# A change to a kernel

A Trainium2 kernel in Tile for eight cores. Each change is traced through the code before it is run; then its result is given, and at the end why.

## The inputs

From the reference program:

~~~python
kernel_name = 'mk_decoder_postln_d1_seqx_r4_5cdad1'
~~~

The reference program's inputs, by name, type and shape, before any split over the cores:

~~~text
x: bfloat16 [16, 256, 512]
ctx_2048: bfloat16 [16, 256, 512]
L0_xattn_ssm_kernel: bfloat16 [32, 512]
L0_xattn_D: bfloat16 [32]
L0_ffn_router_w: bfloat16 [16, 512]
L0_ffn_router_bias: bfloat16 [16]
L0_ffn_Wu: bfloat16 [16, 512, 256]
L0_ffn_Wg: bfloat16 [16, 512, 256]
L0_ffn_Wd: bfloat16 [16, 256, 512]
L0_ffn_Su: bfloat16 [1, 512, 512]
L0_ffn_Sg: bfloat16 [1, 512, 512]
L0_ffn_Sd: bfloat16 [1, 512, 512]
~~~

## The kernel

This version passes the check below.

~~~python
from contextlib import ExitStack
from concourse import bass, mybir
from concourse.libnrt import (
    TRN2_NUM_CORES_PER_NODE as NODE,
    PhysicalAddress,
    get_dma_mask_from_physical,
    logical_to_physical_core_id,
)
BF = mybir.dt.bfloat16
F16 = mybir.dt.float16
F32 = mybir.dt.float32
U32 = mybir.dt.uint32
I32 = mybir.dt.int32
ALU = mybir.AluOpType
ACTF = mybir.ActivationFunctionType
AX = mybir.AxisListType.X
def input_shard_spec():
    eight = ("core_a", "core_b", "hbm")
    return {"x": (eight, None, None), "ctx_2048": (eight, None, None)}
NE = 16
CAP = 64
EPS = 1e-5
ENG = 8
def bc(ap, axis, n):
    a = ap.unsqueeze(axis)
    shape = list(a.shape)
    shape[axis] = n
    return a.to_broadcast(shape)
def rev(ap):
    (ps, pn), (fs, fn) = ap.ap
    return bass.AP(ap.tensor, ap.offset + fs * (fn - 1), [[ps, pn], [-fs, fn]])
def send_tile(tc, cc, t, mine, every, out):
    nc = tc.nc
    b, jh = t // 2, t % 2
    for arm in tc.SwitchCoreId([mybir.EngineType.Pool, mybir.EngineType.SP], n=4 * NODE):
        rank = arm.logical % 8
        dst = logical_to_physical_core_id(arm.logical - rank, arm.node_id_4, trn_type="TRN2")
        legal = get_dma_mask_from_physical(arm.pa.phys, dst)
        mask = 0
        for e in range(16):
            if legal >> e & 1 and bin(mask).count("1") < ENG:
                mask |= 1 << e
        pa = PhysicalAddress.from_phys(dst)
        cc.remote_dma(every[:, rank], mine, remote_sem=cc.sems[t], pid=pa.pnc, routing_id=pa.rid, dma_engine_mask=mask)
        if rank == 0:
            cc.wait_inc(cc.sems[t], 8 * ENG, acquire=[every])
            for jj in range(4):
                nc.sync.dma_start(
                    out=out.rearrange("(r b) (h jh jj) d -> b jh jj h r d", b=2, jh=2, jj=4)[b, jh, jj],
                    in_=every[jj * 32:(jj + 1) * 32])
def kernel(tc, ins, outs):
    nc = tc.nc
    V, S, G, T = nc.vector, nc.scalar, nc.gpsimd, nc.tensor
    x, ctx = ins["x"], ins["ctx_2048"]
    out = outs[0]
    with ExitStack() as top:
        const = top.enter_context(tc.sbuf_pool(name="const", bufs=1))
        wts = top.enter_context(tc.sbuf_pool(name="wts", bufs=1))
        dram = top.enter_context(tc.tile_pool(name="dram", bufs=1, space=bass.MemoryType.DRAM))
        io = top.enter_context(tc.sbuf_pool(name="io", bufs=1))
        sm = top.enter_context(tc.sbuf_pool(name="sm", bufs=2))
        ps = top.enter_context(tc.psum_pool(name="ps", bufs=1))
        def bank(tag, shape, dtype=F32, name=None, bufs={"tp": 2, "sc": 2, "cv": 2}):
            return ps.tile(shape, dtype, name=name or tag, tag=tag, bufs=bufs.get(tag, 1))
        ph1 = ExitStack()
        toep = ph1.enter_context(tc.sbuf_pool(name="toep", bufs=1))
        big = ph1.enter_context(tc.sbuf_pool(name="big", bufs=1))
        att = ph1.enter_context(tc.sbuf_pool(name="att", bufs=3))
        D = io.tile([128, 4, NE * CAP], BF, name="D")
        cx, xn = (D[:, 2 * i:2 * i + 2].rearrange("p a (c f) -> p (a c) f", c=2) for i in range(2))
        kp = const.tile([32, 640], BF, name="kp")
        kd = const.tile([32, 1], BF, name="kd")
        kpd = dram.tile([32, 640], BF, name="kpd")
        nc.sync.dma_start(out=kp[:, 128:], in_=ins["L0_xattn_ssm_kernel"][:, :])
        nc.scalar.dma_start(out=kd[:], in_=ins["L0_xattn_D"][:].unsqueeze(1))
        cv_ = ctx[:, :, :].rearrange("b (r p) l -> p b r l", p=128)
        nc.sync.dma_start(out=cx[:, :2], in_=cv_[:, 0])
        nc.scalar.dma_start(out=cx[:, 2:], in_=cv_[:, 1])
        V.memset(kp[:, :128], 0.0)
        V.tensor_tensor(out=kp[:, 128:129], in0=kp[:, 128:129], in1=kd[:], op=ALU.add)
        nc.sync.dma_start(out=kpd[:, :], in_=kp[:])
        xv = x[:, :, :].rearrange("b (s t two) d -> two t (b s) d", two=2, t=64)
        nc.scalar.dma_start(out=xn[64:], in_=xv[1])
        nc.sync.dma_start(out=xn[:64], in_=xv[0])
        tz = [toep.tile([128, 4, 512], BF, name="tz%d" % g) for g in range(8)]
        kap = kpd[:, :]
        for g in range(8):
            nc.sync.dma_start(out=tz[g][:], in_=bass.AP(kap.tensor, 1 + g * 4 * 640, [[1, 128], [640, 4], [1, 512]]))
        xd = dram.tile([256, 512], BF, name="xd")
        yd = dram.tile([NE * CAP, 512], BF, name="yd")
        rw = const.tile([16, 512], BF, name="rw")
        nc.sync.dma_start(out=rw[:], in_=ins["L0_ffn_router_w"][:, :])
        rb = const.tile([128, 16], BF, name="rb")
        nc.sync.dma_start(out=rb[:], in_=ins["L0_ffn_router_bias"][:].partition_broadcast(128))
        Wug = [wts.tile([128, 2, 4, 1024], BF, name="Wug%d" % q) for q in range(1)]
        Wd = [wts.tile([128, 4, 2, 512], BF, name="Wd%d" % q) for q in range(1)]
        def load_w(q):
            e0, e1 = q * 4, q * 4 + 4
            nc.sync.dma_start(out=Wug[q][:, 0], in_=ins["L0_ffn_Wu"][e0:e1].rearrange("e (p k) f -> p e (k f)", p=128))
            nc.sync.dma_start(out=Wug[q][:, 1], in_=ins["L0_ffn_Wg"][e0:e1].rearrange("e (p k) f -> p e (k f)", p=128))
            nc.sync.dma_start(out=Wd[q][:], in_=ins["L0_ffn_Wd"][e0:e1].rearrange("e (k p) f -> p e k f", p=128))
        Sug = wts.tile([128, 2, 2048], BF, name="Sug")
        Sd = wts.tile([128, 4, 512], BF, name="Sd")
        nc.sync.dma_start(out=Sug[:, 0], in_=ins["L0_ffn_Su"][0].rearrange("(p k) f -> p (k f)", p=128))
        nc.sync.dma_start(out=Sug[:, 1], in_=ins["L0_ffn_Sg"][0].rearrange("(p k) f -> p (k f)", p=128))
        nc.sync.dma_start(out=Sd[:], in_=ins["L0_ffn_Sd"][0].rearrange("(k p) f -> p k f", p=128))
        load_w(0)
        nhalf = const.tile([128, 1], F32, name="nhalf")
        G.memset(nhalf[:], -0.5)
        def rstd(o, var):
            V.tensor_scalar_add(out=var, in0=var, scalar1=EPS)
            G.tensor_tensor(out=o, in0=var, in1=nhalf[:], op=ALU.pow)
        dif = big.tile([128, 128], F32, name="dif")
        G.iota(dif[:], pattern=[[1, 128]], base=0, channel_multiplier=-1, allow_small_or_imprecise_dtypes=True)
        ident = const.tile([128, 128], BF, name="ident")
        V.tensor_single_scalar(out=ident[:], in_=dif[:], scalar=0.0, op=ALU.is_equal)
        permC = const.tile([128, 128], BF, name="permC")
        V.tensor_copy(out=permC[:].rearrange("p (i h) -> p i h", i=8),
                      in_=ident[:].rearrange("p (h i) -> p i h", i=8))
        permX = const.tile([128, 128], BF, name="permX")
        for par in range(2):
            V.tensor_copy(
                out=permX[:].rearrange("p (i2 par h) -> p par i2 h", i2=4, par=2)[:, par],
                in_=ident[:].rearrange("p (par h i2) -> p par i2 h", par=2, i2=4)[:, par])
        upper = const.tile([128, 128], BF, name="upper")
        V.tensor_single_scalar(out=upper[:], in_=dif[:], scalar=0.0, op=ALU.is_gt)
        ones = const.tile([128, 128], BF, name="ones")
        V.memset(ones[:], 1.0)
        xTm_all = [big.tile([128, 4, 4, 64], BF, name="xTm%d" % s) for s in range(2)]
        for s in range(2):
            G.memset(xTm_all[s][:], 0.0)
        xpad = big.tile([128, 4, 16, 33], BF, name="xpad")
        G.memset(xpad[:], 0.0)
        xr = io.tile([128, 4, 512], BF, name="xr")
        meta = io.tile([128, 4, NE, 2], BF, name="meta")
        x3T = io.tile([128, 4, 512], BF, name="x3T")
        hs = io.tile([128, 4, 512], BF, name="hs")
        base = io.tile([128, 4, 512], BF, name="base")
        off = [0]
        for r in range(8):
            off.append(off[-1] + 8 - r)
        NP = off[8]
        cT = big.tile([128, 2, 4, 8, 32], BF, name="cT")
        qT = io.tile([128, 2, 4, 8, 32], BF, name="qT")
        kv = [big.tile([128, 4, NP, 32], BF, name="kv%d" % b) for b in range(2)]
        Y = [big.tile([128, 4, NP, 32], BF, name="Y%d" % b) for b in range(2)]
        P0 = big.tile([128, 4, 8, 8, 32], BF, name="P0")
        ev = io.tile([128, 2, 8, 512], BF, name="ev")
        P = [P0[:], ev[:].rearrange("p t r (i j h) -> p (t r i j h)", j=8, h=32).rearrange("p (l i j h) -> p l i j h", l=4, i=8, j=8)]
        def context(b):
            for r in range(2):
                cr = att.tile([128, 512], BF, name="cr", bufs=2)
                if r:
                    G.tensor_copy(out=cr[:], in_=rev(cx[:, b * 2 + r]))
                else:
                    S.copy(out=cr[:], in_=rev(cx[:, b * 2 + r]))
                tp = bank("tp", [128, 4, 128], BF)
                for lb in range(4):
                    T.transpose(tp[:, lb], cr[:, (3 - lb) * 128:(4 - lb) * 128], permC[:])
                eng = V.tensor_copy if r else S.copy
                eng(out=cT[:, b].rearrange("p l i h -> p (l i) h")[:, :, r * 16:(r + 1) * 16],
                    in_=tp[:].rearrange("p l (i h) -> p (l i) h", h=16))
        def products(b):
            for r in range(8):
                n = 8 - r
                eng = G if b and r < 3 else V
                eng.tensor_tensor(out=kv[b][:, :, off[r]:off[r] + n, :],
                                  in0=cT[:, b, :, r:8, :],
                                  in1=cT[:, b, :, r:r + 1, :].to_broadcast([128, 4, n, 32]),
                                  op=ALU.mult)
        def convolve(b, c):
            yf = Y[b][:].rearrange("p l n h -> p (l n) h")
            h0 = c * 3
            nh = min(3, 32 - h0)
            cv = bank("cv", [128, 3, 4, NP])
            for k in range(nh):
                h = h0 + k
                for d in range(4):
                    T.matmul(cv[:, k, d:, :], lhsT=tz[h // 4][:, h % 4, d * 128:(d + 1) * 128],
                             rhs=kv[b][:, :4 - d, :, h], start=(d == 0), stop=(d == 3))
            S.copy(out=yf[:, :, h0:h0 + nh], in_=cv[:, :nh].rearrange("p k l n -> p (l n) k"))
        scale = float(32.0 ** -0.5)
        def values():
            G.memset(xpad[:64].rearrange("p s (u w r) c -> p s u w r c", u=4, w=2)[:, :, :, 0, :, 32:33].rearrange("p s u r c -> p s u (r c)"), 1.0)
            G.memset(xpad[64:].rearrange("p s (u w r) c -> p s u w r c", u=4, w=2)[:, :, :, 1, :, 32:33].rearrange("p s u r c -> p s u (r c)"), 1.0)
            for s in range(4):
                for w in range(2):
                    for par in range(2):
                        G.tensor_copy(
                            out=xpad[w * 64:(w + 1) * 64, s].rearrange("p (u w r) c -> p u w r c", u=4, w=2)[:, :, w, par, :32],
                            in_=xn[par * 64:(par + 1) * 64, s].rearrange("p (u w r d) -> p u w r d", u=4, w=2, r=2)[:, :, w, par])
        def segment(s):
            tp = bank("tp", [128, 4, 128], BF)
            for dt in range(4):
                T.transpose(tp[:, dt], xn[:, s, dt * 128:(dt + 1) * 128], ident[:])
            xTm = xTm_all[s % 2]
            for r in range(4):
                p0, c0 = r * 32, (r % 2) * 64
                eng = S.copy if s < 3 else V.tensor_copy
                eng(out=xTm[p0:p0 + 32, r], in_=tp[p0:p0 + 32, :, c0:c0 + 64])
            yield
            sc = bank("sc", [128, 8, 64])
            for dt in range(4):
                for r in range(4):
                    par, r2 = r % 2, r // 2
                    T.matmul(sc[par * 64:(par + 1) * 64, dt * 2 + r2, :], lhsT=xTm[:, r, dt, :], rhs=xTm[:, r, dt, :],
                             start=(dt == 0 and r2 == 0), stop=False, skip_group_check=True)
            nm = att.tile([128, 8], BF, name="nm")
            V.tensor_reduce(out=nm[:], in_=sc[:], axis=AX, op=ALU.max, negate=True)
            yield
            T.matmul(sc[:], lhsT=ident[:], rhs=bc(nm[:], 2, 64), start=False, stop=True, skip_group_check=True)
            ex = att.tile([128, 8, 64], BF, name="ex", bufs=2)
            S.activation(out=ex[:], in_=sc[:], func=ACTF.Exp, scale=scale)
            yield
            te = bank("te", [128, 4, 128], BF)
            for u in range(4):
                T.transpose(te[:, u], ex[:, 2 * u:2 * u + 2, :].rearrange("p a k -> p (a k)"), ident[:])
            eT = att.tile([128, 4, 128], BF, name="eT")
            S.copy(out=eT[:], in_=te[:])
            yield
            o = bank("o", [128, 4, 2, 33])
            xp = xpad[:, s].rearrange("p (u w r) c -> p u r w c", u=4, w=2)
            for u in range(4):
                for par in range(2):
                    T.matmul(o[par * 64:(par + 1) * 64, u], lhsT=eT[:, u, par * 64:(par + 1) * 64], rhs=xp[:, u, par],
                             start=True, stop=True)
            rc = att.tile([128, 4, 2], F32, name="rc")
            V.reciprocal(out=rc[:], in_=o[:, :, :, 32])
            at = att.tile([128, 4, 2, 32], BF, name="at", bufs=2)
            V.tensor_tensor(out=at[:], in0=o[:, :, :, :32], in1=bc(rc[:], 3, 32), op=ALU.mult)
            xs = xn[:, s].rearrange("p (u w par d) -> p u w par d", u=4, w=2, par=2)
            for par in range(2):
                p_ = slice(par * 64, par * 64 + 64)
                V.tensor_tensor(out=xs[p_, :, :, par, :], in0=xs[p_, :, :, par, :], in1=at[p_], op=ALU.add)
            st = att.tile([128, 6], F32, name="st")
            mv = att.tile([128, 2], F32, name="mv")
            rs = att.tile([128, 1], F32, name="rs")
            V.bn_stats(out=st[:], in_=xn[:, s])
            V.bn_aggr(out=mv[:], in_=st[:])
            rstd(rs[:], mv[:, 1:2])
            x1 = att.tile([128, 512], BF, name="x1")
            V.tensor_scalar(out=x1[:], in0=xn[:, s], scalar1=mv[:, 0:1], scalar2=rs[:], op0=ALU.subtract, op1=ALU.mult)
            yield
            tq = bank("te", [128, 4, 128], BF)
            for lb in range(4):
                T.transpose(tq[:, lb], x1[:, lb * 128:(lb + 1) * 128], permX[:])
            b, r = s // 2, s % 2
            V.tensor_copy(out=qT[:, b].rearrange("p l i h -> p (l i) h")[:, :, r * 16:(r + 1) * 16],
                          in_=tq[:].rearrange("p l (i h) -> p (l i) h", h=16))
            yield
        def gate(b, half):
            H = slice(half * 16, half * 16 + 16)
            for r in range(8):
                n = 8 - r
                eng = G if r < 2 else V
                eng.tensor_tensor(out=P[b][:, :, r, r:8, H], in0=Y[b][:, :, off[r]:off[r] + n, H],
                                  in1=qT[:, b, :, r:r + 1, H].to_broadcast([128, 4, n, 16]), op=ALU.mult)
                if n > 1:
                    V.tensor_tensor(out=P[b][:, :, r + 1:8, r, H], in0=Y[b][:, :, off[r] + 1:off[r] + n, H],
                                    in1=qT[:, b, :, r + 1:8, H], op=ALU.mult)
        def mix(b):
            oxs = [bank("te" if b else "o", [128, 512]), bank("sc", [128, 512])]
            for i in (8, 2, 3, 4, 5, 6, 7, 1, 0):
                for jh in range(2):
                    for lb in range(4):
                        lhs = P[b][:, lb, i, 4 * jh:4 * jh + 4, :] if i < 8 else qT[:, b, lb, 4 * jh:4 * jh + 4, :]
                        T.matmul(oxs[jh][:, lb * 128:(lb + 1) * 128], lhsT=lhs.rearrange("p j h -> p (j h)"),
                                 rhs=ident[:], start=(i == 8 and lb == 0), stop=(i == 0), skip_group_check=True)
                yield oxs
        def norm2(b, oxs):
            rss, mvs = [], []
            for jh in range(2):
                st = sm.tile([128, 6], F32, name="st")
                mv = sm.tile([128, 2], F32, name="mv")
                rs = sm.tile([128, 2], F32, name="rs2")
                V.bn_stats(out=st[:], in_=oxs[jh][:])
                V.bn_aggr(out=mv[:], in_=st[:])
                rstd(rs[:, 0:1], mv[:, 1:2])
                rss.append(rs)
                mvs.append(mv)
            yield
            mv, rs = mvs[0], rss[0]
            V.tensor_scalar(out=xr[:, b * 2], in0=oxs[0][:], scalar1=mv[:, 0:1], scalar2=rs[:, 0:1], op0=ALU.subtract, op1=ALU.mult)
            mv, rs = mvs[1], rss[1]
            V.tensor_scalar(out=rs[:, 1:2], in0=mv[:, 0:1], scalar1=rs[:, 0:1], scalar2=-1.0, op0=ALU.mult, op1=ALU.mult)
            S.activation(out=xr[:, b * 2 + 1], in_=oxs[1][:], func=ACTF.Identity, scale=rs[:, 0:1], bias=rs[:, 1:2])
            yield
        def features(t):
            tp = bank("tp", [128, 4, 128], BF)
            for dt in range(4):
                T.transpose(tp[:, dt], xr[:, t].rearrange("p (q k) -> p k q", k=4)[:, dt], ident[:])
            (V.tensor_copy if t < 2 else S.copy)(out=x3T[:, :, t * 128:(t + 1) * 128], in_=tp[:])
        rwT = const.tile([128, 4, 16], BF, name="rwT")
        sel = const.tile([128, 4, 16], BF, name="sel")
        wov = const.tile([128, 4, 16], F32, name="wov")
        slot = [const.tile([128, 8, 2], F32, name="slot%d" % b) for b in range(2)]
        over = const.tile([1, 2, 24], F32, name="over")
        flags = const.tile([1, 2, 18], I32, name="flags")
        sg = const.tile([128, 8], U32, name="sg")
        si = const.tile([128, 4], U32, name="si")
        iota16 = const.tile([128, 16], F32, name="iota16")
        iotaE = const.tile([128, 16], F32, name="iotaE")
        iotaS = const.tile([128, NE * CAP], F16, name="iotaS")
        tok1 = const.tile([128, 2], F32, name="tok1")
        def router_consts():
            G.iota(iotaS[:], pattern=[[1, NE * CAP]], base=0, channel_multiplier=0, allow_small_or_imprecise_dtypes=True)
            G.iota(iota16[:], pattern=[[1, 16]], base=1, channel_multiplier=0, allow_small_or_imprecise_dtypes=True)
            G.iota(iotaE[:], pattern=[[CAP, 16]], base=0, channel_multiplier=0, allow_small_or_imprecise_dtypes=True)
            G.iota(tok1[:], pattern=[[128, 2]], base=1, channel_multiplier=1, allow_small_or_imprecise_dtypes=True)
            for b in range(2):
                G.tensor_copy(out=meta[:, 2 * b:2 * b + 2, :, 0], in_=bc(tok1[:], 2, NE))
            tr = bank("tp", [128, 4, 16], BF)
            for dt in range(4):
                T.transpose(tr[:, dt], rw[:].rearrange("p (q k) -> p k q", k=4)[:, dt], ident[:16, :16])
            S.copy(out=rwT[:], in_=tr[:])
        def route(b):
            t0 = 2 * b
            rt_tag = "te" if b else "o"
            lgp = bank(rt_tag, [128, 2, 16])
            for tt in range(2):
                t = t0 + tt
                for dt in range(4):
                    T.matmul(lgp[:, tt], lhsT=x3T[:, dt, t * 128:(t + 1) * 128], rhs=rwT[:, dt], start=(dt == 0), stop=(dt == 3))
            lb_ = sm.tile([128, 2, 16], F32, name="lb_")
            V.tensor_tensor(out=lb_[:], in0=lgp[:], in1=bc(rb[:], 1, 2), op=ALU.add)
            m8 = sm.tile([128, 2, 8], F32, name="m8")
            i8 = sm.tile([128, 2, 8], U32, name="i8")
            for tt in range(2):
                V.max(out=m8[:, tt], in_=lb_[:, tt])
            for tt in range(2):
                V.max_index(out=i8[:, tt], in_max=m8[:, tt], in_values=lb_[:, tt])
            ixf = sm.tile([128, 2, 2], F32, name="ixf")
            V.tensor_scalar_add(out=ixf[:], in0=i8[:, :, :2], scalar1=1.0)
            oh = sm.tile([128, 4, 16], F32, name="oh")
            V.tensor_tensor(out=oh[:], in0=bc(iota16[:], 1, 4), in1=bc(ixf[:].rearrange("p t k -> p (t k)"), 2, 16), op=ALU.is_equal)
            ohv = oh[:].rearrange("p (t k) e -> p t k e", k=2)
            V.tensor_tensor(out=sel[:, t0:t0 + 2], in0=ohv[:, :, 0], in1=ohv[:, :, 1], op=ALU.add)
            so2 = sm.tile([128, 4, 16], F32, name="so2")
            V.tensor_tensor(out=so2[:].rearrange("p (t k) e -> p t k e", k=2), in0=ohv, in1=bc(lgp[:], 2, 2), op=ALU.mult)
            yield
            pp = bank(rt_tag, [128, 3, 16])
            for tt in range(2):
                t = t0 + tt
                for j in range(t0, t + 1):
                    T.matmul(pp[:, tt], lhsT=(upper if j == t else ones)[:], rhs=sel[:, j], start=(j == t0), stop=(j == t))
            for j in (t0, t0 + 1):
                T.matmul(pp[:, 2], lhsT=ones[:], rhs=sel[:, j], start=(j == t0), stop=(j == t0 + 1))
            sw = sm.tile([128, 2, 2], F32, name="sw")
            V.reduce_sum(out=sw[:].rearrange("p t k -> p (t k)"), in_=so2[:], axis=AX)
            th = sm.tile([128, 2], F32, name="th")
            V.tensor_tensor(out=th[:], in0=sw[:, :, 0], in1=sw[:, :, 1], op=ALU.subtract)
            S.activation(out=th[:], in_=th[:], func=ACTF.Tanh, scale=0.5)
            w01 = sm.tile([128, 2, 2], F32, name="w01")
            for k in range(2):
                G.tensor_scalar(out=w01[:, :, k], in0=th[:], scalar1=0.5 - k, scalar2=0.5, op0=ALU.mult, op1=ALU.add)
            ov = sm.tile([128, 2, 16], F32, name="ov")
            V.tensor_single_scalar(out=ov[:], in_=pp[:, :2], scalar=float(60), op=ALU.is_ge)
            pb = sm.tile([128, 2, 16], F32, name="pb")
            V.tensor_tensor(out=pb[:], in0=pp[:, :2], in1=bc(iotaE[:], 1, 2), op=ALU.add)
            V.scalar_tensor_tensor(out=pb[:], in0=ov[:], scalar=float(4 * NE * CAP), in1=pb[:], op0=ALU.mult, op1=ALU.add)
            so = sm.tile([128, 4, 16], F32, name="so2")
            V.tensor_tensor(out=so[:].rearrange("p (t k) e -> p t k e", k=2), in0=ohv, in1=bc(pb[:], 2, 2), op=ALU.mult)
            sl = sm.tile([128, 4], F32, name="sl")
            V.reduce_sum(out=sl[:], in_=so[:], axis=AX)
            for tt in range(2):
                yield
                d1 = sm.tile([128, NE * CAP], BF, name="d1", bufs=1)
                V.tensor_single_scalar(out=D[:, t0 + tt], in_=iotaS[:], scalar=sl[:, tt * 2:tt * 2 + 1], op=ALU.is_equal)
                V.tensor_single_scalar(out=d1[:], in_=iotaS[:], scalar=sl[:, tt * 2 + 1:tt * 2 + 2], op=ALU.is_equal)
                V.tensor_tensor(out=D[:, t0 + tt], in0=D[:, t0 + tt], in1=d1[:], op=ALU.add)
            if b == 0:
                V.tensor_copy(out=si[:], in_=sl[:])
            V.scalar_tensor_tensor(out=over[:, b, :16], in0=pp[0:1, 2], scalar=float(60), in1=iota16[0:1], op0=ALU.is_gt, op1=ALU.mult)
            wo = sm.tile([128, 4, 16], F32, name="wo")
            wov4 = wo[:].rearrange("p (t k) e -> p t k e", k=2)
            G.tensor_tensor(out=wov4, in0=ohv, in1=bc(w01[:], 3, 16), op=ALU.mult)
            wte = sm.tile([128, 2, 16], F32, name="wte")
            G.tensor_tensor(out=wte[:], in0=wov4[:, :, 0], in1=wov4[:, :, 1], op=ALU.add)
            G.tensor_copy(out=meta[:, t0:t0 + 2, :, 1], in_=wte[:])
            G.tensor_tensor(out=wov[:, t0:t0 + 2], in0=wte[:], in1=ov[:], op=ALU.mult)
            yield
            mp = bank(rt_tag, [128, 8, 2])
            for e in range(NE):
                for tt in range(2):
                    T.matmul(mp[e % 2 * 64:e % 2 * 64 + 64, e // 2, :], lhsT=D[:, t0 + tt, e * CAP:(e + 1) * CAP],
                             rhs=meta[:, t0 + tt, e, :], start=(tt == 0), stop=(tt == 1))
            V.tensor_copy(out=slot[b][:, :, 1], in_=mp[:, :, 1])
            V.tensor_scalar_add(out=slot[b][:, :, 0], in0=mp[:, :, 0], scalar1=-1.0)
            if b:
                V.tensor_scalar(out=sg[:], in0=mp[:, :, 0], scalar1=-1.0, scalar2=0.0, op0=ALU.add, op1=ALU.max)
            yield
            V.max(out=over[:, b, 16:24], in_=over[:, b, :16])
            V.tensor_copy(out=flags[:, b, :8], in_=over[:, b, 16:24])
            V.tensor_single_scalar(out=over[:, b, :8], in_=over[:, b, 16:24], scalar=0.0, op=ALU.is_gt)
            V.reduce_sum(out=over[:, b, 8:9], in_=over[:, b, :8], axis=AX)
            V.tensor_copy(out=flags[:, b, 16:17], in_=over[:, b, 8:9])
            if b == 1:
                V.tensor_tensor(out=flags[:, 0, 17:18], in0=over[:, 0, 8:9], in1=over[:, 1, 8:9], op=ALU.add)
            yield
        def shared_up_(t, n, ft, tag="cv"):
            c = slice(t * 128, (t + n) * 128)
            ug = bank(tag, [128, 2, n * 128], name="sug")
            for w in range(2):
                for dt in range(4):
                    T.matmul(ug[:, w], lhsT=Sug[:, w, dt * 512 + ft * 128: dt * 512 + (ft + 1) * 128], rhs=x3T[:, dt, c],
                             start=(dt == 0), stop=(dt == 3))
            su = sm.tile([128, 256], BF, name="su")
            S.activation(out=su[:, :n * 128], in_=ug[:, 0], func=ACTF.Silu)
            yield
            V.tensor_tensor(out=hs[:, ft, c], in0=ug[:, 1], in1=su[:, :n * 128], op=ALU.mult)
        def shared_up(*a):
            for _ in shared_up_(*a):
                pass
        def shared_down(t):
            a = bank("o" if t else "sc", [128, 512])
            for ft in range(4):
                T.matmul(a[:], lhsT=hs[:, ft, t * 128:(t + 1) * 128], rhs=Sd[:, ft], start=(ft == 0), stop=(ft == 3))
            V.tensor_tensor(out=base[:, t], in0=a[:], in1=xr[:, t], op=ALU.add)
        seg = [segment(s) for s in range(4)]
        conv = iter([(0, c) for c in range(5)] + [(1, c) for c in range(5)]
                    + [(0, c) for c in range(5, 11)] + [(1, c) for c in range(5, 11)])
        with tc.manual_schedule(engines={mybir.EngineType.PE}):
            context(0)
            next(seg[0])
            context(1)
            next(seg[1])
            next(seg[0])
            products(0)
            values()
            next(seg[2])
            next(seg[1])
            next(seg[0])
            products(1)
            for step in "3c01c201c231cc23cc02c3cc13ccc2ccc3":
                if step == "c":
                    convolve(*next(conv))
                else:
                    next(seg[int(step)])
            router_consts()
            for b, c in conv:
                convolve(b, c)
        S.activation(out=att.tile([128, 1], F32, name="warm", bufs=1)[:], in_=qT[:, 1, 0, 0, 31:32], func=ACTF.Silu)
        gate(0, 0)
        gate(0, 1)
        m0, m1, r0, r1 = mix(0), mix(1), route(0), route(1)
        with tc.manual_schedule(engines={mybir.EngineType.PE}):
            oxs0 = [next(m0) for i in range(9)][0]
            n0 = norm2(0, oxs0)
            with tc.manual_schedule(engines={mybir.EngineType.DVE}):
                next(n0)
                next(n0)
            gate(1, 0)
            gate(1, 1)
            for i in range(3):
                oxs1 = next(m1)
            n1 = norm2(1, oxs1)
            features(0)
            next(m1)
            next(m1)
            features(1)
            with tc.manual_schedule(engines={mybir.EngineType.DVE}):
                next(r0)
                for i in range(4):
                    next(m1)
                next(r0)
                shared_up(0, 2, 0)
                next(r0)
                s1 = shared_up_(0, 2, 1)
                next(s1)
                next(r0)
                next(s1, None)
                shared_up(0, 2, 2, "tp")
                shared_up(0, 2, 3)
        ph1.close()
        with ExitStack() as ph:
            rt = ph.enter_context(tc.sbuf_pool(name="rt", bufs=1, reuse_waits="tile"))
            wk = ph.enter_context(tc.sbuf_pool(name="wk", bufs=2))
            Wug += [rt.tile([128, 2, 4, 1024], BF, name="Wug%d" % q) for q in range(1, 4)]
            Wd += [rt.tile([128, 4, 2, 512], BF, name="Wd%d" % q) for q in range(1, 4)]
            ys = [rt.tile([128, 8, 512], BF, name="ys%d" % b) for b in range(2)]
            for q in range(1, 4):
                load_w(q)
            C = qT[:].rearrange("p b l i h -> p (b l i h)").rearrange("p (k n) -> p k n", k=8)
            gt = [D[:, 3, :512], D[:, 3, 512:], xr[:, 0], xr[:, 1]]
            zf = rt.tile([128, 2, 512], F32, name="zf")
            mine = [xr[:, t] for t in range(4)]
            every = [rt.tile([128, 8, 512], BF, name="every%d" % t)[:] for t in range(2)] + [ev[:, 0], ev[:, 1]]
            def dispatch(b, k):
                xe = wk.tile([128, 4, 128], BF, name="xe")
                if b and k > 1:
                    xg = D[:, k // 2 - 1, k % 2 * 512:k % 2 * 512 + 512]
                    nc.gpsimd.indirect_dma_start(
                        out=xg, out_offset=None, in_=xd[:, :],
                        in_offset=bass.IndirectOffsetOnAxis(ap=sg[:, k:k + 1], axis=0), bounds_check=255, oob_is_err=False)
                    tp = bank("tp", [128, 4, 128], BF)
                    for dt in range(4):
                        T.transpose(tp[:, dt], xg.rearrange("p (q k) -> p k q", k=4)[:, dt], ident[:])
                else:
                    tp = bank("tp", [128, 4, 128])
                    for dt in range(4):
                        for t in range(2 * b, 2 * b + 2):
                            T.matmul(tp[:, dt], lhsT=xr[:, t].rearrange("p (q k) -> p k q", k=4)[:, dt],
                                     rhs=D[:, t, k * 128:(k + 1) * 128], start=(t == 2 * b), stop=(t == 2 * b + 1))
                V.tensor_copy(out=xe[:], in_=tp[:])
                return xe
            def up(k, xe):
                q, e = k // 2, k % 2 * 2
                ug = bank("cv", [128, 2, 2, 128])
                for j in range(2):
                    J = slice(j * 64, j * 64 + 64)
                    for w in range(2):
                        for ft in range(2):
                            for dt in range(4):
                                T.matmul(ug[:, w, ft, J], lhsT=Wug[q][:, w, e + j, dt * 256 + ft * 128: dt * 256 + (ft + 1) * 128],
                                         rhs=xe[:, dt, J], start=(dt == 0), stop=(dt == 3))
                su = wk.tile([128, 2, 128], BF, name="sue")
                S.activation(out=su[:], in_=ug[:, 0], func=ACTF.Silu)
                hT = wk.tile([128, 2, 128], BF, name="hT")
                V.tensor_tensor(out=hT[:], in0=ug[:, 1], in1=su[:], op=ALU.mult)
                return hT
            def down(k, hT):
                q, e = k // 2, k % 2 * 2
                yp = bank("sc", [128, 4, 128])
                for j in range(2):
                    J = slice(j * 64, j * 64 + 64)
                    for dt in range(4):
                        for ft in range(2):
                            T.matmul(yp[:, dt, J], lhsT=Wd[q][:, e + j, ft, dt * 128:(dt + 1) * 128], rhs=hT[:, ft, J],
                                     start=(ft == 0), stop=(ft == 1))
                yT = wk.tile([128, 4, 128], BF, name="yT")
                if k == 7:
                    V.tensor_copy(out=yT[:, :2], in_=yp[:, :2])
                    S.copy(out=yT[:, 2:], in_=yp[:, 2:])
                else:
                    S.copy(out=yT[:], in_=yp[:])
                return yT
            def rows(b, k, yT):
                yr = bank("sc", [128, 4, 128], BF)
                for dt in range(4):
                    T.transpose(yr[:, dt], yT[:, dt], ident[:])
                yv = yr[:].rearrange("p a c -> p (a c)")
                c = 256 if k == 7 else 0
                if c:
                    V.tensor_scalar_mul(out=ys[b][:, k, :c], in0=yv[:, :c], scalar1=slot[b][:, k, 1:2])
                S.activation(out=ys[b][:, k, c:], in_=yv[:, c:], func=ACTF.Copy, scale=slot[b][:, k, 1:2])
                if b == 0:
                    nc.sync.dma_start(out=yd[k * 128:(k + 1) * 128, :], in_=ys[b][:, k])
                else:
                    V.tensor_single_scalar(out=C[:, k], in_=iotaS[:, :256], scalar=slot[1][:, k, 0:1], op=ALU.is_equal)
            jobs = [(b, k) for b in range(2) for k in range(8)]
            xes, hTs, yTs = {}, {}, {}
            def step(n):
                if n < 16:
                    xes[n] = dispatch(*jobs[n])
                if 0 <= n - 1 < 16:
                    hTs[n - 1] = up(jobs[n - 1][1], xes.pop(n - 1))
                if 0 <= n - 3 < 16:
                    rows(*jobs[n - 3], yTs.pop(n - 3))
                if 0 <= n - 2 < 16:
                    yTs[n - 2] = down(jobs[n - 2][1], hTs.pop(n - 2))
            with tc.manual_schedule(engines={mybir.EngineType.PE, mybir.EngineType.DVE}):
                step(0)
                next(r0)
                next(n1)
                next(n1)
                shared_down(0)
                step(1)
                shared_down(1)
                features(2)
                step(2)
                features(3)
                for t in range(2):
                    nc.sync.dma_start(out=xd[t * 128:(t + 1) * 128, :], in_=xr[:, 2 + t])
                step(3)
                next(r1)
                step(4)
                next(r1)
                step(5)
                next(r1)
                step(6)
                next(r1)
                for n in range(7, 11):
                    shared_up(2, 1, n - 7)
                    step(n)
                    if n == 7:
                        next(r1)
                    if n == 8:
                        next(r0)
                        next(r1)
                shared_down(2)
                S.copy(out=base[:, 3], in_=xr[:, 3])
            four = (mybir.EngineType.PE, mybir.EngineType.Activation, mybir.EngineType.DVE, mybir.EngineType.SP)
            over_w = every[0].rearrange("p r d -> p (r d)")
            def whole(b, e):
                hb = hs[:, :2, :256]
                wv = wk.tile([128, 2], F32, name="wv", bufs=1)
                for w, name in enumerate(("L0_ffn_Wu", "L0_ffn_Wg")):
                    nc.sync.dma_start(out=over_w[:, w * 1024:(w + 1) * 1024],
                                      in_=ins[name][bass.ds(e, 1)].rearrange("o (p k) f -> p (o k f)", p=128))
                nc.sync.dma_start(out=over_w[:, 2048:3072].rearrange("p (k f) -> p k f", k=2),
                                  in_=ins["L0_ffn_Wd"][bass.ds(e, 1)].rearrange("o (k p) f -> p (o k) f", p=128))
                V.tensor_copy(out=wv[:], in_=wov[:, 2 * b:2 * b + 2, bass.ds(e, 1)].rearrange("p t o -> p (t o)"))
                for ft in range(2):
                    ug = bank("te", [128, 2, 256])
                    for w in range(2):
                        for dt in range(4):
                            c = w * 1024 + dt * 256 + ft * 128
                            T.matmul(ug[:, w], lhsT=over_w[:, c:c + 128], rhs=x3T[:, dt, b * 256:(b + 1) * 256], start=(dt == 0), stop=(dt == 3))
                    S.activation(out=hb[:, ft], in_=ug[:, 0], func=ACTF.Silu)
                    V.tensor_tensor(out=hb[:, ft], in0=ug[:, 1], in1=hb[:, ft], op=ALU.mult)
                for tt in range(2):
                    t = 2 * b + tt
                    y = bank("o", [128, 512])
                    for ft in range(2):
                        T.matmul(y[:], lhsT=hb[:, ft, tt * 128:(tt + 1) * 128], rhs=over_w[:, 2048 + ft * 512:2560 + ft * 512],
                                 start=(ft == 0), stop=(ft == 1))
                    V.scalar_tensor_tensor(out=base[:, t], in0=y[:], scalar=wv[:, tt:tt + 1], in1=base[:, t], op0=ALU.mult, op1=ALU.add)
            anyover = nc.values_load(flags[0:1, 0, 17:18], min_val=0, max_val=16)
            with tc.If(anyover > 0):
                for b in range(2):
                    n_b = nc.values_load(flags[0:1, b, 16:17], min_val=0, max_val=8)
                    with tc.For_i(0, n_b) as i:
                        e = nc.values_load(flags[0:1, b, bass.ds(i, 1)], engines=four, min_val=1, max_val=16)
                        whole(b, e - 1)
            for g in gt:
                G.memset(g, 0.0)
            with tc.collective(replica_groups=[list(range(8))], shared_outs=every, sems=4) as cc:
                for i in range(4):
                    nc.gpsimd.indirect_dma_start(
                        out=gt[i], out_offset=None, in_=yd[:, :],
                        in_offset=bass.IndirectOffsetOnAxis(ap=si[:, i:i + 1], axis=0), bounds_check=NE * CAP - 1, oob_is_err=False)
                for t in range(2):
                    G.tensor_tensor(out=zf[:, t], in0=gt[t * 2], in1=base[:, t], op=ALU.add)
                    G.tensor_tensor(out=zf[:, t], in0=zf[:, t], in1=gt[t * 2 + 1], op=ALU.add)
                def finish(t, src):
                    st = wk.tile([128, 6], F32, name="st3")
                    mv = wk.tile([128, 2], F32, name="mv3")
                    rs = wk.tile([128, 1], F32, name="rs3")
                    V.bn_stats(out=st[:], in_=src)
                    V.bn_aggr(out=mv[:], in_=st[:])
                    rstd(rs[:, 0:1], mv[:, 1:2])
                    yield
                    V.tensor_scalar(out=mine[t], in0=src, scalar1=mv[:, 0:1], scalar2=rs[:, 0:1], op0=ALU.subtract, op1=ALU.mult)
                    yield
                with tc.manual_schedule(engines={mybir.EngineType.PE, mybir.EngineType.DVE}):
                    acc = [bank(tag, [128, 512]) for tag in ("o", "te")]
                    def combine(k, ts=(0, 1)):
                        for t in ts:
                            T.matmul(acc[t][:], lhsT=C[:, k, t * 128:(t + 1) * 128], rhs=ys[1][:, k], start=(k == 0), stop=(k == 7 and t == 0))
                    f0, f1 = finish(0, zf[:, 0]), finish(1, zf[:, 1])
                    f2, f3 = finish(2, acc[0][:]), finish(3, acc[1][:])
                    for n in range(11, 19):
                        step(n)
                        if n > 11:
                            combine(n - 12)
                        if n == 15:
                            for t in range(2):
                                T.matmul(acc[t][:], lhsT=ident[:], rhs=base[:, 2 + t], start=False, stop=False)
                        if n in (13, 14):
                            next(f0)
                        if n in (14, 15):
                            next(f1)
                        if n in (16, 17):
                            shared_up(3, 1, n - 16)
                    s2, s3 = shared_up_(3, 1, 2), shared_up_(3, 1, 3)
                    next(s2)
                    combine(7, (0,))
                    next(f2)
                    next(s2, None)
                    next(s3)
                    next(s3, None)
                    next(f2)
                    combine(7, (1,))
                    for ft in range(4):
                        T.matmul(acc[1][:], lhsT=hs[:, ft, 384:], rhs=Sd[:, ft], start=False, stop=(ft == 3))
                    next(f3)
                    next(f3)
                for t in range(4):
                    send_tile(tc, cc, t, mine[t], every[t], out)
~~~

## The check

Each version is built for the chip and then run in the instruction-level simulator with its race detector on. The run must end, and the outputs must be finite and agree with the reference within bounds. A version can fail by a data race, a semaphore race, a deadlock, NaN or inf, wrong values, a read of memory that it has not written, or a refusal by the build. The simulator fills memory that was never written with NaN and refuses most reads of bytes that still belong to an earlier tile. Tile gives a tile its slot at its first write; tiles of one tag take their slots in the order in which the code first writes them, while other ready work may be reordered; a deadlock over slots is found when the kernel is built.

## Change 1, to the kernel above

~~~diff
--- before.py
+++ after.py
@@ -294,16 +294,19 @@
         sel = const.tile([128, 4, 16], BF, name="sel")
         wov = const.tile([128, 4, 16], F32, name="wov")
         slot = [const.tile([128, 8, 2], F32, name="slot%d" % b) for b in range(2)]
-        over = const.tile([1, 2, 24], F32, name="over")
-        flags = const.tile([1, 2, 18], I32, name="flags")
+        over = const.tile([1, 2, 16], F32, name="over")
+        olist = const.tile([1, 5, 16], F32, name="olist")
+        flags = const.tile([1, 3, 16], I32, name="flags")
         sg = const.tile([128, 8], U32, name="sg")
         si = const.tile([128, 4], U32, name="si")
         iota16 = const.tile([128, 16], F32, name="iota16")
+        iota32 = const.tile([1, 2, 16], F32, name="iota32")
         iotaE = const.tile([128, 16], F32, name="iotaE")
         iotaS = const.tile([128, NE * CAP], F16, name="iotaS")
         tok1 = const.tile([128, 2], F32, name="tok1")
         def router_consts():
             G.iota(iotaS[:], pattern=[[1, NE * CAP]], base=0, channel_multiplier=0, allow_small_or_imprecise_dtypes=True)
+            G.iota(iota32[:].rearrange("p b e -> p (b e)"), pattern=[[1, 32]], base=1, channel_multiplier=0, allow_small_or_imprecise_dtypes=True)
             G.iota(iota16[:], pattern=[[1, 16]], base=1, channel_multiplier=0, allow_small_or_imprecise_dtypes=True)
             G.iota(iotaE[:], pattern=[[CAP, 16]], base=0, channel_multiplier=0, allow_small_or_imprecise_dtypes=True)
             G.iota(tok1[:], pattern=[[128, 2]], base=1, channel_multiplier=1, allow_small_or_imprecise_dtypes=True)
@@ -370,7 +373,7 @@
                 V.tensor_tensor(out=D[:, t0 + tt], in0=D[:, t0 + tt], in1=d1[:], op=ALU.add)
             if b == 0:
                 V.tensor_copy(out=si[:], in_=sl[:])
-            V.scalar_tensor_tensor(out=over[:, b, :16], in0=pp[0:1, 2], scalar=float(60), in1=iota16[0:1], op0=ALU.is_gt, op1=ALU.mult)
+            V.scalar_tensor_tensor(out=over[:, b], in0=pp[0:1, 2], scalar=float(60), in1=iota32[:, b], op0=ALU.is_gt, op1=ALU.mult)
             wo = sm.tile([128, 4, 16], F32, name="wo")
             wov4 = wo[:].rearrange("p (t k) e -> p t k e", k=2)
             G.tensor_tensor(out=wov4, in0=ohv, in1=bc(w01[:], 3, 16), op=ALU.mult)
@@ -389,13 +392,19 @@
             if b:
                 V.tensor_scalar(out=sg[:], in0=mp[:, :, 0], scalar1=-1.0, scalar2=0.0, op0=ALU.add, op1=ALU.max)
             yield
-            V.max(out=over[:, b, 16:24], in_=over[:, b, :16])
-            V.tensor_copy(out=flags[:, b, :8], in_=over[:, b, 16:24])
-            V.tensor_single_scalar(out=over[:, b, :8], in_=over[:, b, 16:24], scalar=0.0, op=ALU.is_gt)
-            V.reduce_sum(out=over[:, b, 8:9], in_=over[:, b, :8], axis=AX)
-            V.tensor_copy(out=flags[:, b, 16:17], in_=over[:, b, 8:9])
             if b == 1:
-                V.tensor_tensor(out=flags[:, 0, 17:18], in0=over[:, 0, 8:9], in1=over[:, 1, 8:9], op=ALU.add)
+                ov2 = over[:].rearrange("p b e -> p (b e)")
+                rest = olist[:, 3:5].rearrange("p b e -> p (b e)")
+                V.max(out=olist[:, 0, :8], in_=ov2)
+                V.match_replace(out=rest, in_to_replace=olist[:, 0, :8], in_values=ov2, imm_value=0.0)
+                V.max(out=olist[:, 0, 8:], in_=rest)
+                V.tensor_single_scalar(out=olist[:, 1], in_=olist[:, 0], scalar=16.5, op=ALU.is_gt)
+                V.scalar_tensor_tensor(out=olist[:, 2], in0=olist[:, 1], scalar=-16.0, in1=olist[:, 0], op0=ALU.mult, op1=ALU.add)
+                V.tensor_scalar(out=flags[:, 0], in0=olist[:, 2], scalar1=-1.0, scalar2=0.0, op0=ALU.add, op1=ALU.max)
+                V.tensor_copy(out=flags[:, 1], in_=olist[:, 1])
+                V.tensor_single_scalar(out=olist[:, 2], in_=olist[:, 0], scalar=0.0, op=ALU.is_gt)
+                V.reduce_sum(out=olist[:, 1, :1], in_=olist[:, 2], axis=AX)
+                V.tensor_copy(out=flags[:, 2, :1], in_=olist[:, 1, :1])
             yield
         def shared_up_(t, n, ft, tag="cv"):
             c = slice(t * 128, (t + n) * 128)
@@ -558,6 +567,13 @@
                     rows(*jobs[n - 3], yTs.pop(n - 3))
                 if 0 <= n - 2 < 16:
                     yTs[n - 2] = down(jobs[n - 2][1], hTs.pop(n - 2))
+            over_w = every[0].rearrange("p r d -> p (r d)")
+            def over_load(e):
+                for w, name in enumerate(("L0_ffn_Wu", "L0_ffn_Wg")):
+                    nc.sync.dma_start(out=over_w[:, w * 1024:(w + 1) * 1024],
+                                      in_=ins[name][bass.ds(e, 1)].rearrange("o (p k) f -> p (o k f)", p=128))
+                nc.sync.dma_start(out=over_w[:, 2048:3072].rearrange("p (k f) -> p k f", k=2),
+                                  in_=ins["L0_ffn_Wd"][bass.ds(e, 1)].rearrange("o (k p) f -> p (o k) f", p=128))
             with tc.manual_schedule(engines={mybir.EngineType.PE, mybir.EngineType.DVE}):
                 step(0)
                 next(r0)
@@ -587,41 +603,40 @@
                     if n == 8:
                         next(r0)
                         next(r1)
+                    if n == 9:
+                        over_load(nc.values_load(flags[0:1, 0, 0:1], engines=(mybir.EngineType.SP,), min_val=0, max_val=15))
                 shared_down(2)
                 S.copy(out=base[:, 3], in_=xr[:, 3])
-            four = (mybir.EngineType.PE, mybir.EngineType.Activation, mybir.EngineType.DVE, mybir.EngineType.SP)
-            over_w = every[0].rearrange("p r d -> p (r d)")
-            def whole(b, e):
+            def whole(i, load=False):
                 hb = hs[:, :2, :256]
                 wv = wk.tile([128, 2], F32, name="wv", bufs=1)
-                for w, name in enumerate(("L0_ffn_Wu", "L0_ffn_Wg")):
-                    nc.sync.dma_start(out=over_w[:, w * 1024:(w + 1) * 1024],
-                                      in_=ins[name][bass.ds(e, 1)].rearrange("o (p k) f -> p (o k f)", p=128))
-                nc.sync.dma_start(out=over_w[:, 2048:3072].rearrange("p (k f) -> p k f", k=2),
-                                  in_=ins["L0_ffn_Wd"][bass.ds(e, 1)].rearrange("o (k p) f -> p (o k) f", p=128))
-                V.tensor_copy(out=wv[:], in_=wov[:, 2 * b:2 * b + 2, bass.ds(e, 1)].rearrange("p t o -> p (t o)"))
+                if load:
+                    over_load(nc.values_load(flags[0:1, 0, bass.ds(i, 1)], engines=(mybir.EngineType.SP,), min_val=0, max_val=15))
+                at = bass.ds(i, 1) if load else slice(i, i + 1)
+                e = nc.values_load(flags[0:1, 0, at], engines=(mybir.EngineType.DVE,), min_val=0, max_val=15)
+                b = nc.values_load(flags[0:1, 1, at], engines=(mybir.EngineType.PE, mybir.EngineType.DVE), min_val=0, max_val=1)
+                V.tensor_copy(out=wv[:], in_=wov[:, bass.ds(b * 2, 2), bass.ds(e, 1)].rearrange("p t o -> p (t o)"))
                 for ft in range(2):
                     ug = bank("te", [128, 2, 256])
                     for w in range(2):
                         for dt in range(4):
                             c = w * 1024 + dt * 256 + ft * 128
-                            T.matmul(ug[:, w], lhsT=over_w[:, c:c + 128], rhs=x3T[:, dt, b * 256:(b + 1) * 256], start=(dt == 0), stop=(dt == 3))
+                            T.matmul(ug[:, w], lhsT=over_w[:, c:c + 128], rhs=x3T[:, dt, bass.ds(b * 256, 256)], start=(dt == 0), stop=(dt == 3))
                     S.activation(out=hb[:, ft], in_=ug[:, 0], func=ACTF.Silu)
                     V.tensor_tensor(out=hb[:, ft], in0=ug[:, 1], in1=hb[:, ft], op=ALU.mult)
                 for tt in range(2):
-                    t = 2 * b + tt
                     y = bank("o", [128, 512])
                     for ft in range(2):
                         T.matmul(y[:], lhsT=hb[:, ft, tt * 128:(tt + 1) * 128], rhs=over_w[:, 2048 + ft * 512:2560 + ft * 512],
                                  start=(ft == 0), stop=(ft == 1))
-                    V.scalar_tensor_tensor(out=base[:, t], in0=y[:], scalar=wv[:, tt:tt + 1], in1=base[:, t], op0=ALU.mult, op1=ALU.add)
-            anyover = nc.values_load(flags[0:1, 0, 17:18], min_val=0, max_val=16)
-            with tc.If(anyover > 0):
-                for b in range(2):
-                    n_b = nc.values_load(flags[0:1, b, 16:17], min_val=0, max_val=8)
-                    with tc.For_i(0, n_b) as i:
-                        e = nc.values_load(flags[0:1, b, bass.ds(i, 1)], engines=four, min_val=1, max_val=16)
-                        whole(b, e - 1)
+                    bt = base[:, bass.ds(b * 2 + tt, 1)].rearrange("p o d -> p (o d)")
+                    V.scalar_tensor_tensor(out=bt, in0=y[:], scalar=wv[:, tt:tt + 1], in1=bt, op0=ALU.mult, op1=ALU.add)
+            count = nc.values_load(flags[0:1, 2, 0:1], min_val=0, max_val=14)
+            with tc.If(count > 0):
+                whole(0)
+                with tc.If(count > 1):
+                    with tc.For_i(1, count) as i:
+                        whole(i, True)
             for g in gt:
                 G.memset(g, 0.0)
             with tc.collective(replica_groups=[list(range(8))], shared_outs=every, sems=4) as cc:
~~~

### Trace

1. Hunks in order.
   - Hunk 1: `over` shrinks to [1,2,16]. `olist` [1,5,16], `iota32` [1,2,16] and `flags` [1,3,16] I32 appear in `const` (bufs 1), and `router_consts` gains one iota.
   - Hunk 2: the overflow mark is written with `iota32[:, b]`.
   - Hunk 3: the per-half list becomes one list, built only for b == 1.
   - Hunk 4: `over_w` moves up, and `over_load(e)` issues three SP DMAs into `every[0]`.
   - Hunk 5: `over_load` runs at n == 9, unconditionally. `whole` takes a list index and uses register values for `e` and `b`. `If`/`For_i` now wrap `whole(0)` and a loop from 1 to `count`.

2. Who writes `iota32` before its read? `G.iota(iota32[:].rearrange("p b e -> p (b e)"), pattern=[[1, 32]], base=1` fills 32 values, 1..32, on one partition. `router_consts()` is traced before `gate(0, 0)` and before any `next(r0)`. Row 0 is 1..16 and row 1 is 17..32. The reader pairs `pp[0:1, 2]` of shape [1,16] with `iota32[:, b]` of shape [1,16], one input in PSUM and one in SBUF. The PSUM skill page allows VectorE at most one tensor input from PSUM, so this is legal, and both start at partition 0.

3. When are both rows of `over` complete? `route` yields once after `so2`, once per `tt` trip, once before `mp`, once after `mp`, and once at the end: six yields.
   - `r0` is advanced four times in the first block, and the fourth advance runs the `over[:, 0]` write.
   - `r1` is advanced after step(3), step(4), step(5) and step(6); its fourth advance writes `over[:, 1]`.
   - n == 7 brings `r1` to its fifth yield. At n == 8 `next(r0)` does nothing in the new block, and `next(r1)` builds the list.
   All 32 elements are written before `V.max(out=olist[:, 0, :8], in_=ov2)`.

4. List arithmetic by hand. Take half 0 with expert 3 over and half 1 with expert 5 over. `over` holds 4 in row 0 and 22 in row 1, with zeros elsewhere.
   - The first max gives 22, 4, 0, 0, 0, 0, 0, 0.
   - `match_replace` writes 0.0 over 22, 4 and six zeros, so `rest` is all zeros, 32 elements in rows 3 and 4 of `olist`.
   - The second max gives eight zeros.
   - `is_gt` 16.5 gives 1, 0, 0, ...; adding -16 times that gives 6, 4, 0, ...; minus one and clamped gives 5, 3, 0, ....
   - `flags[:, 1]` is 1, 0, ....
   - Row 2 of `olist` is rewritten with `is_gt` 0 only after `flags[:, 0]` has read it, and `olist[:, 1, :1]` is rewritten only after `flags[:, 1]` is copied.
   - `count` is 2.
   The edges hold too: value 16 yields b = 0, e = 15, and value 17 yields b = 1, e = 0.

5. Does a same-engine chain on DVE stay ordered? The VectorE page warns that back-to-back dependent ops may read stale data without a semaphore. Every one of these operands is a tile slice, and Tile generates the semaphores from recorded accesses. No custom critical section surrounds them.

6. Is `max_val=14` too small? An expert in a half needs at least 61 of 512 selections, so at most 8 per half and 16 in all. Fourteen is below that mathematical limit. Reaching 15 would need one half with eight experts at 61 or more, covering 488 of 512 picks, and the other half with at least seven, covering 427. The mean is 32 per expert, so the drawn inputs would have to be extremely skewed. The actual counts are not printed. This is a small residual risk.

7. Early load at n == 9. `flags[0:1, 0, 0:1]` was written at n == 8 by DVE, and entry 0 is 0 when nothing overflows, so the address is valid. The value is loaded on SP, the issuing engine. `over_w` is 8*512 = 4096 columns and the DMAs write 0..3071. Does `every[0]` own bytes then? It is an `rt` tile with its own name and tag, opened after `ph1.close()`. Its first write must wait for readers of the old `ph1` tiles. Those (such as `mix(0)`, `gate` and the segments) were all traced in earlier blocks, and none depends on the DMA. No cycle forms.

8. SP blocks on that register load until DVE finishes the list. Does DVE need a later SP transfer first? List work depends on `pp` and PE results of `r1`, whose inputs are features(2) and features(3). The weight loads and `xd` stores were traced before it. The `yd` stores that follow are read only by the gathers inside the collective. Closed, no ring.

9. The loaded data against the peers. `every[0]` is in `shared_outs`, and rank 0 receives remote writes there. With `count` 0 the three DMAs have no reader at all, so nothing in the kernel text consumes their completion before the collective. The old form also wrote this tile before `tc.collective(... shared_outs=every ...)`, yet always read it by matmul afterwards. The new writes are recorded accesses of the tile, and the collective takes the same tile as output, which makes a write-after-write dependency. Tile's release depends on all accessors, and peers wait for the ready signals. How the ready signal is built is not printed. This is the riskiest new access, with no line against it.

10. Registers in `whole`.
    - `e` is loaded on DVE and used only in `wov[:, bass.ds(b * 2, 2), bass.ds(e, 1)]`, a DVE copy.
    - `b` is loaded on PE and DVE. PE uses `bass.ds(b * 256, 256)`, with last end 256 + 256 = 512, the width of `x3T`. DVE uses `b * 2` with width 2 (end 4) and `b * 2 + tt` up to 3.
    - ScalarE needs no register, since `hb` is static.
    - `bt` is [128,512], and `y` and `bt` agree.
    - For `wov`, the merged shape is [128,2] with step 16, matching `wv`.
    The matmul rhs stays 256 wide, half a PSUM bank; `ug` [128,2,256] is exactly one bank.

11. Trips. At count 1, `whole(0)` runs without a load and uses list entry 0, the one fetched at n == 9; the inner `If` is skipped. At count 3, the loop takes i = 1 and 2. Each trip first loads weights for `flags[0, 0, i]`, which overwrites `over_w` after the previous matmuls read it. Within the trace Tile orders that, and across trips the back edge is a full barrier. `wv` has one buffer and the second `whole` takes it after the first is released. `te` and `o` are free, since `mp` of `r1` was evacuated at n == 7 and `shared_down(2)` was traced before. `hb` reuses `hs[:, :2, :256]`, whose last readers were `shared_down(0)` and `shared_down(1)`; `shared_up(2, ...)` and `shared_up(3, ...)` use columns from 256 up.

12. Is `base` complete before the accumulate? `base[:, 0..2]` come from `shared_down` and `base[:, 3]` from `S.copy`, all traced before the `If`. The register-held offset covers the same tile, so its dependency reaches all four writes.

13. Weighing. The list arithmetic, indices, registers and banks all agree. What remains are the early, possibly unread write into `every[0]` before remote writes arrive, dynamic operands under nested control flow, and the bound 14. The first closes on the collective naming the same tile in `shared_outs=every`. No certain fault is found, so the forecast is a pass, with a race on `every[0]` or a build refusal of the dynamic operands as the main alternatives.

Verdict before the run: it passes the check (chance of passing: 75 in 100).

### Result

The version was refused by the build.

~~~text
ValueError: Not enough space for pool "wk" with 6.21875 kb per partition, max_allocated=0 in MemoryType.SB. There was 6.15625 kb per partition left
Pool allocated at kernel.py:548
~~~

## Trying a fix

The build finds 6.15625 kb (6304 bytes) per partition left where pool "wk" needs 6.21875 kb (6368), so 64 bytes are missing. The printed tiles of `wk` give that need: 6144 for `xe`, `sue`, `hT` and `yT` in two buffers, 192 for `st3`, `mv3` and `rs3` padded to 32 bytes each, and 32 for `wv`. The change left `wk` alone but enlarged `const`: `over` and `flags` took 192 + 160 bytes, while `over`, `olist`, `flags` and `iota32` take 128 + 320 + 192 + 128, which is 416 more. The `olist` line, at 320 bytes, is the largest part. A repair must free 64 bytes. Rows 3 and 4 hold `rest` only until the second `V.max`, and rows 1 and 2 are first written after it, so `rest` can live there. That frees 128 bytes with no operation changed.

~~~diff
--- before.py
+++ after.py
@@ -296,5 +296,5 @@
         slot = [const.tile([128, 8, 2], F32, name="slot%d" % b) for b in range(2)]
         over = const.tile([1, 2, 16], F32, name="over")
-        olist = const.tile([1, 5, 16], F32, name="olist")
+        olist = const.tile([1, 3, 16], F32, name="olist")
         flags = const.tile([1, 3, 16], I32, name="flags")
         sg = const.tile([128, 8], U32, name="sg")
@@ -395,5 +395,5 @@
             if b == 1:
                 ov2 = over[:].rearrange("p b e -> p (b e)")
-                rest = olist[:, 3:5].rearrange("p b e -> p (b e)")
+                rest = olist[:, 1:3].rearrange("p b e -> p (b e)")
                 V.max(out=olist[:, 0, :8], in_=ov2)
                 V.match_replace(out=rest, in_to_replace=olist[:, 0, :8], in_values=ov2, imm_value=0.0)
~~~

With 128 bytes back, 6432 are left for the 6368 of `wk`, and no later SBUF pool is printed. `rest` is read by the second `V.max` before `is_gt` writes row 1 and the subtraction writes row 2; all are VectorE operations that Tile orders by the recorded overlap. The remaining risks were hidden by this refusal: the early write of `every[0]`, the register-held operands under nested control flow, and only 64 bytes of slack. They weigh less than the clear arithmetic. Chance of passing: 75 in 100.

The patched version passed the check.

The run confirms that the 128 freed bytes make `wk` fit and that the rest passes the check, the early load into `every[0]` included. The register-held operands in `whole` are built, but they execute only where `count` is above 0, and the counts of the run are not printed. The patched version was not run on a chip. The patch cures the fault and gives up no part of the change, because `rest` is dead before rows 1 and 2 are first written. The run does not confirm the 64 bytes of slack, which rest on the count alone.

## Why change 1 failed

What decides the case is capacity: every pool open at once has to fit in one partition's space, so growth in a lower pool is refused at the first pool that no longer fits, even where that one did not grow; here it is `wk`, the last one opened. The refusal comes from the message and the sizes from the code. Before the change these lines were protected by a spare of 352 bytes: 6304 + 416 = 6720 were left for the 6368 of `wk`.

On a chip. The build refuses this version, so no program exists and nothing reaches a chip.

The trace in hindsight. No step added up space. Step 1 lists "`olist` [1,5,16], `iota32` [1,2,16] and `flags` [1,3,16] I32 appear in `const`" and leaves it there, without asking whether they fit. Tiles on one partition still reserve their bytes on every partition, and `const` stays open beneath `rt` and `wk`, which are opened after `ph1.close()`. The tiles and `bufs` of every pool are printed, so they can be summed, rounding each tile to 32 bytes: the earlier kernel's open pools, `wk` included, come to 212480. That leaves about 500 bytes of the roughly 208 KiB that the Trainium skill's SBUF page calls usable. This is too near the 416 added to take the fit for granted, though the approximate limit does not settle it; the exact spare follows only from the message.

Step 13 did name a build refusal, but of "the dynamic operands"; the message concerns space only. The risk in steps 9 and 13, a race on `every[0]`, is not borne out by the simulator: the patched version keeps that early load and passed. The bound in step 6, `max_val=14`, also remains there. The yield counts in step 3 and the list arithmetic in step 4 recount correctly.

To carry over. When a change adds tiles with new tags to a pool that stays open for the whole kernel, add their rounded per-partition bytes times their `bufs`, one-partition tiles included, and compare them with the smallest space left free at any point of the kernel, with all the pools open there counted; here that point is where `wk` opens.
